# A change to a kernel

A Trainium2 kernel in raw Bass. Each change is traced through the code before it is run; then its result is given, and at the end why.

## The inputs

The reference program's inputs, by name, type and shape:

~~~text
x: float32 [32, 56, 128]
ctx_1024: float32 [32, 1500, 128]
L0_attn_w_qkv: float32 [384, 128]
L0_attn_w_proj: float32 [128, 128]
L0_attn_b_proj: float32 [128]
L0_xattn_wq: float32 [128, 128]
L0_xattn_wk: float32 [128, 128]
L0_xattn_wv: float32 [128, 128]
L0_xattn_w_proj: float32 [128, 128]
L0_xattn_b_proj: float32 [128]
L0_ffn_bn_gamma: float32 [128]
L0_ffn_bn_beta: float32 [128]
L0_ffn_w_q: float32 [2048, 128]
L0_ffn_keys_p: float32 [8, 32, 2, 128]
L0_ffn_down: float32 [8192, 128]
L0_ffn_up: float32 [8192, 128]
~~~

## The kernel

This version passes the check below. Parts that the changes do not touch are left out, as marked.

~~~python
import concourse.bass as bass
from concourse import mybir
from contextlib import ExitStack
F32 = mybir.dt.float32
F16 = mybir.dt.float16
U16 = mybir.dt.uint16
U32 = mybir.dt.uint32
ALU = mybir.AluOpType
ACT = mybir.ActivationFunctionType
AX = mybir.AxisListType
B, T, C = 32, 56, 128
CTX = 1500
HEADS, HD = 16, 8
NH, NK, TOPK = 8, 32, 8
TP = 64
PAIRS = B // 2
# ... lines 17 to 27 left out
TILE = 128
DUOS = TOK // (2 * TILE)
EXPERTS = NK * NK
U, V = 128, 8
HK = NH * TOPK
# ... lines 33 to 39 left out
PACK_A = [("wq", C), ("wqs", C), ("wk", C), ("wks", C), ("ident", C), ("wv", C), ("cos", 2 * TP), ("sin", 2 * TP),
          ("slot", 4), ("bias1", C), ("wproj", C), ("xwq", C), ("xwk", C), ("xwv", C), ("xproj", C),
          ("bias2", C), ("gamma", 1), ("beta", 1)]
ROW_GROUPS = ((0, 2), (2, 8), (8, PAIRS))
PACK_B = [("keys", 2 * NH * NK), ("down", EXPERTS), ("up", EXPERTS)]
def columns(pack):
    at, out = 0, {}
    for name, n in pack:
        out[name] = (at, at + n)
        at += n
    return out, at
class Chain:
    def __init__(self, eng, sem):
        self.eng, self.sem, self.base, self.n = eng, sem, 0, 0
    def did(self, ins):
        ins.then_inc(self.sem, 1)
        self.n += 1
        return ins
    def wait(self, but=0):
# ... lines 59 to 68 left out
def decoder_block(nc, x, zeros, ctx, ctx_t, pack_a, pack_b, pack_q, out):
# ... lines 70 to 72 left out
    with ExitStack() as stack:
# ... lines 74 to 81 left out
        def wb(name):
            return KB[:, cb[name][0]:cb[name][1]]
        ident = wa("ident")
        XA = sb("XA", [128, 4 * PAIRS * C])
        def xpart(n):
            return XA[:, n * PAIRS * C:(n + 1) * PAIRS * C].rearrange("p (a c) -> p a c", c=C)
        x0 = xpart(0)
        fwq = XA[:, 0:2 * NH * C]
        xl2T = XA[:, PAIRS * C:2 * PAIRS * C]
        x1 = xpart(2)
        q2T = XA[:, 3 * PAIRS * C:4 * PAIRS * C]
        xn_ = sb("xn", [128, PAIRS, C])
        x2 = sb("x2", [128, PAIRS, C])
# ... lines 95 to 101 left out
        A2 = sb("A2", [128, C])
        Wvp = sb("Wvp", [128, C])
        Wsim = sb("Wsim", [128, 2 * NH * NK])
        CTXF = 2 * NT * C
# ... lines 106 to 108 left out
        def take(n):
            at = used[0]
            used[0] += n
            assert used[0] <= ARENA, (used[0], ARENA)
            return AR[:, at:at + n]
# ... lines 114 to 124 left out
        xc = [take(C) for _ in range(2)]
# ... lines 126 to 133 left out
        att = take(C)
        attT = take(C)
# ... lines 136 to 149 left out
        xbn = sb("xbn", [128, 2, TILE])
        x2s = sb("x2s", [128, 2, TILE])
        val = sb("val", [128, 2, 2, NH, TOPK])
        idx = sb("idx", [128, 2, 2, NH, TOPK], U16)
        idf = sb("idf", [128, 2, 2, NH, TOPK])
        cand = sb("cand", [128, 2, NH, NCAND])
        cexp = sb("cexp", [128, NCAND, 2, NH])
        best = sb("best", [128, 2, NH, TOPK])
        pos = sb("pos", [128, 2, NH, TOPK], U16)
# ... lines 159 to 167 left out
        both = halves[:, :, :].rearrange("p n w -> p (n w)").bitcast(F32)
# ... lines 169 to 175 left out
        iota_c = sb("iota_c", [128, NCAND, HK], U16)
        res = sb("res", [128, 2, C])
        PS = stack.enter_context(nc.psum_tensor("PS", [128, 8, BANK], F32))
        ground = x2[:, 0:4, :].rearrange("p a c -> p (a c)")
        X_BANKS = (5, 5, 4, 4)
        Q_BANKS = (0, 4, 4, 4)
        HALF = PAIRS // 2
        P_BANKS = (5, 6, 3)
        O_BANK = 7
        def y_bank(p):
            return O_BANK if isinstance(p, int) and p == PAIRS - 1 else 4
        TURNS = ((1, 0, 0), (1, 1, 1), (1, 2, 2), (0, 0, 4), (0, 1, 5), (0, 2, 6), (1, 3, 3), (0, 3, 0))
        def bank(n, a=0, b=BANK):
            return PS[:, n, a:b]
        s = {n: sem(n) for n in (
            "pads_in x_in0 x_in1 x_in2 ka_in ka2_in kb_in out_done ctx0 ctx1 ctx2 ctx3 "
            "dve pool apart apart_pool zeros_done ground_done folded fold_copied "
            "ln1_var ln1_std xc_ready xcT_psum xcT_ready qk_psum rope_ready rot_q_ready s1_half kx_ready bias_added "
            "s1_psum s1_read v_psum vx_ready p1_ready p1T_psum p1T_ready o1_psum att_ready attT_psum attT_ready "
            "y1_psum x1_done "
# ... lines 196 to 202 stand in the diff
        def _(sp):
            sp.sem_inc(s["out_done"], 16)
            rows_out = out.rearrange("b t c -> (b t) c")
            for b in range(2):
                sp.dma_start(x0[b * TP + T:(b + 1) * TP, :, :], zeros).then_inc(s["pads_in"], 16)
            rows_in = x.rearrange("(a b) t c -> b t a c", b=2)
            def load_rows(n):
                half = slice(*ROW_GROUPS[n])
                for b in range(2):
                    sp.dma_start(x0[b * TP:b * TP + T, half, :], rows_in[b, :, half, :]).then_inc(s[f"x_in{n}"], 16)
            load_rows(0)
            load_rows(1)
            load_rows(2)
            sp.dma_start(KA[:, first_a:na], pack_a[:, first_a:na]).then_inc(s["ka2_in"], 16)
            def load(p):
                sp.dma_start(ring_rows[p % RING], ctx[p]).then_inc(s[f"ctx{p % RING}"], 16)
            def load_turned(p):
                n = p % TURNS_AHEAD
                sp.dma_start(turned_rows[n], ctx_t[p]).then_inc(s[f"cT_in{n}"], 16)
            for p in range(RING):
# ... lines 223 to 227 left out
            sp.dma_start(fwq, pack_q).then_inc(s["kb_in"], 16)
# ... lines 229 to 245 left out
        def _(pool):
            ch = Chain(pool, s["pool"])
            for n in range(2):
                ch.did(nc.gpsimd.memset(prob1[n][:, :, T:TP], 0.0))
                ch.did(nc.gpsimd.memset(vx[n], 0.0))
            ch.wait()
            for n in range(2):
                ch.did(nc.gpsimd.memset(vx[n][0:TP, :, :, 2 * HD:2 * HD + 1], 1.0))
            ch.wait()
            for n in range(2):
                ch.did(nc.gpsimd.memset(vx[n][TP:128, :, :, 2 * HD + 1:VW], 1.0))
# ... lines 257 to 273 left out
            ch.did(nc.gpsimd.memset(placed[:, :, :], 0.0))
            ch.did(nc.gpsimd.iota(iota_v[:, :, :], pattern=[[1, V], [0, TILE]], base=0, channel_multiplier=0))
            ch.did(nc.gpsimd.iota(iota_u[:, :], pattern=[[1, V]], base=0, channel_multiplier=0))
            for c0, c1, first in MARKED:
                ch.did(nc.gpsimd.iota(iota_c[:, c0:c1, :], pattern=[[1, c1 - c0], [0, HK]], base=first, channel_multiplier=0))
            ch.did(nc.gpsimd.tensor_copy(ident16[:, :], ident))
            ch.wait()
            pool.sem_inc(s["iota_done"], 1)
            pool.wait_ge(s["t_copied"], 12)
            nc.gpsimd.memset(hit[:, FULL:NCAND, :, :], 0.0).then_inc(s["iota_done"], 1)
            def numbers(i, t):
                pool.wait_ge(s["index_ready"], 2 * i + (t + 1))
                if t == 0 and not (isinstance(i, int) and i == 0):
                    pool.wait_ge(s["picks"], i)
                pool.sem_inc(s["apart_pool"], 1)
                ch.did(nc.gpsimd.tensor_scalar(idf[:, t, 0], idx[:, t, 0], float(NK), 0.0, ALU.mult, ALU.add))
                ch.did(nc.gpsimd.tensor_copy(idf[:, t, 1], idx[:, t, 1]))
                ch.wait()
                ch.did(nc.gpsimd.tensor_tensor(
                    cexp[:, :, t, :].rearrange("p (a b) h -> p a b h", b=4)[:, 0:4:3],
                    idf[:, t, 0, :, 0:1].rearrange("p h (a o) -> p a o h", o=1).to_broadcast([128, 2, 4, NH]),
                    idf[:, t, 1, :, :].rearrange("p h (a b) -> p a b h", a=2), ALU.add))
                for a0, na_, nb_, at in ((1, 1, 4, 4), (2, 2, 2, 8), (4, 4, 1, 16)):
                    ch.did(nc.gpsimd.tensor_tensor(
                        cexp[:, at:at + na_ * nb_, t, :].rearrange("p (a b) h -> p a b h", b=nb_),
                        idf[:, t, 0, :, a0:a0 + na_].rearrange("p h (a o) -> p a o h", o=1).to_broadcast([128, na_, nb_, NH]),
                        idf[:, t, 1, :, 0:nb_].rearrange("p h (o b) -> p o b h", o=1).to_broadcast([128, na_, nb_, NH]), ALU.add))
# ... lines 301 to 304 left out
            def experts(i, t):
                if t == 0:
                    pool.wait_ge(s["cand_ready"], 2 * i + 2)
                ch.wait()
                pool.wait_ge(s["hit_ready"], 2 * i + (t + 1))
                for c0, c1, k0 in ((0, FULL, 0), (FULL, NCAND, LATE)):
                    h4 = hit[:, c0:c1, t, :].rearrange("p c (h k) -> p c h k", h=NH)[:, :, :, k0:TOPK]
                    last = nc.gpsimd.tensor_tensor(h4, h4, cexp[:, c0:c1, t, :].rearrange("p c (h o) -> p c h o", o=1).to_broadcast([128, c1 - c0, NH, TOPK - k0]),
                                                   ALU.mult)
                last.then_inc(s["expert_ready"], 1)
            def mix(i, gated, tiles=2):
                pool.wait_ge(s["mix_copied"], 2 * i + 2)
                pool.wait_ge(s["h_done"], (V // 2) * (i + 1))
                if gated:
                    pool.wait_ge(s["cand_ready"], 2 * i + 5)
# ... lines 320 to 342 left out
        def within(p):
            return not isinstance(p, int) or 0 <= p < PAIRS
        def after(p, n):
            return not isinstance(p, int) or p >= n
        def before(i, n):
            return not isinstance(i, int) or i + n < DUOS
        def at(p, n):
            return isinstance(p, int) and p == n
# ... lines 351 to 363 left out
        def _(act):
# ... lines 365 to 375 left out
                act.wait_ge(s["s1_read"], p + 1)
                nc.scalar.activation(prob1[par][:, :, 0:T], prob1[par][:, :, 0:T], ACT.Exp, scale=HD ** -0.5).then_inc(s["p1_ready"], 1)
            def att_copy(p):
                act.wait_ge(s["attT_psum"], p + 1)
                nc.scalar.activation(attT, bank(7, 0, 128), ACT.Copy).then_inc(s["attT_ready"], 1)
            def values(p, par):
                act.wait_ge(s["v_psum"], p + 1)
                if after(p, 2):
                    act.wait_ge(s["o1_psum"], p - 1)
                for a in range(2):
                    r = slice(a * TP, (a + 1) * TP)
                    nc.scalar.activation(vx[par][r, :, :, a * HD:(a + 1) * HD], bank(5, 0, 128)[r].rearrange("p (b h d) -> p b h d", b=2, d=HD),
                                         ACT.Copy).then_inc(s["vx_ready"], 1)
            def row_copy(p, par):
                act.wait_ge(s["xcT_psum"], p + 1)
                nc.scalar.activation(xcT[par], bank(6, 256, 384), ACT.Copy).then_inc(s["xcT_ready"], 1)
            def prob_copy(p):
                for g in range(2):
                    act.wait_ge(s["p1T_psum"], 2 * p + (g + 1))
                    nc.scalar.activation(prob1T[:, 4 * g:4 * g + 4, :], bank(3 + g).rearrange("p (h n) -> p h n", h=4), ACT.Copy).then_inc(s["p1T_ready"], 1)
# ... lines 396 to 403 stand in the diff
                if at(p, PAIRS - 3):
                    act.wait_ge(s["folded"], 2)
                    for n, dst in enumerate((A2, Wvp)):
                        nc.scalar.activation(dst[:, :], bank(5, 256 + n * 128, 384 + n * 128), ACT.Copy).then_inc(s["fold_copied"], 1)
                if at(p, PAIRS - 2):
# ... lines 409 to 414 stand in the diff
                    row_copy(p + 2, par)
                if at(p, -2):
                    first_deviations(1)
                if at(p, 1):
                    first_deviations(2)
                if at(p, PAIRS - 1):
                    rows_copy(0)
                if within(p - 1):
                    prob_copy(p - 1)
            def deviations(p0, p1, n):
                act.wait_ge(s["ln_var"], n)
                nc.scalar.activation(rstd[:, p0:p1], veps[:, p0:p1], ACT.Sqrt).then_inc(s["ln_std"], 1)
            def rows_copy(g):
                act.wait_ge(s["t_psum"], g + 1)
                nc.scalar.activation(xl2T[:, g * BANK:(g + 1) * BANK], bank(X_BANKS[g]), ACT.Copy).then_inc(s["t_copied"], 1)
            def queries_copy(g):
                act.wait_ge(s["q2_psum"], g + 1)
                nc.scalar.activation(q2T[:, g * BANK:(g + 1) * BANK], bank(Q_BANKS[g]), ACT.Copy).then_inc(s["q2_copied"], 1)
            def prob_copies(p):
                for g in (0, 1):
                    act.wait_ge(s["p2T_psum"], NG * p + (g + 1))
                    nc.scalar.activation(prob2T[0:ROWS, g * TG:(g + 1) * TG, :],
                                         bank(P_BANKS[g])[0:ROWS, :].rearrange("p (t n) -> p t n", t=TG),
                                         ACT.Copy).then_inc(s["p2T_a"], 1)
# ... lines 439 to 442 left out
            def out_copy(p):
                act.wait_ge(s["o2T_psum"], p + 1)
                nc.scalar.activation(oT, bank(y_bank(p), 128, 256), ACT.Copy).then_inc(s["oT_ready"], 1)
# ... lines 446 to 450 left out
            queries_copy(1)
            exps(1, 1)
            def step(p, par):
                out_copy(p - 1)
                prob_copies(p)
                exps(p + 1, 1 - par)
            for p, last in ((1, rows_copy), (2, queries_copy), (3, rows_copy), (4, queries_copy)):
                step(p, p % 2)
                last(2 + (p - 1) // 2)
            with act.Fori(0, 2) as i:
                for j in range(4):
                    step(4 * i + (j + 5), (j + 5) % 2)
            step(13, 1)
            deviations(0, PAIRS - 4, 3)
            step(14, 0)
            prob_copies(15)
            out_copy(14)
            table_ahead(0, ACT.Sqrt)
            def token_copies(n0, n1):
                for n in range(n0, n1):
                    normal, g, b = TURNS[n]
# ... lines 472 to 487 stand in the diff
                nc.scalar.activation(xbn[:, t, :], xlT[:, bass.ds(i * 2 * TILE + t * TILE, TILE)], ACT.Identity,
                                     scale=bsc[:, 2:3], bias=bsc[:, 3:4]).then_inc(s["xbn_ready"], 1)
            def weights(i, t):
                act.wait_ge(s["best_ready"], 2 * i + (t + 1))
                if after(i, 1) and t == 0:
                    act.wait_ge(s["ew_psum"], i)
                nc.scalar.activation(weight[:, t, :].rearrange("p (h k) -> p h k", h=NH), best[:, t], ACT.Sigmoid).then_inc(s["weight_ready"], 1)
            def mix_copies(i, b0, b1):
                for b in range(b0, b1):
                    act.wait_ge(s["bank_spread"], 4 * i + (b + 1))
                    last = nc.scalar.activation(act_w[:, :, :, b * 32:(b + 1) * 32].rearrange("p t v n -> p (t v) n"),
                                                bank(b).rearrange("p (n w) -> p w n", w=2 * V), ACT.Copy, scale=1.0 / W_UP)
                last.then_inc(s["mix_copied"], 1)
            def weights_between(i):
                mix_copies(i, 0, 3)
                weights(i + 1, 1)
                mix_copies(i, 3, 4)
            def last_rows():
                act.wait_ge(s["out_done"], 16 * (DUOS - 1) + 16)
                for t in range(2):
                    act.wait_ge(s["out_psum"], DUOS + t)
                    nc.scalar.activation(res[:, t, :], bank(4 + t, 0, 128), ACT.Copy).then_inc(s["res_ready"], 1)
            def rows(i):
                act.wait_ge(s["out_psum"], i + 1)
                act.wait_ge(s["out_done"], 16 * i + 16)
                nc.scalar.activation(res[:, :, :], bank(7, 0, 256).rearrange("p (t c) -> p t c", t=2), ACT.Copy).then_inc(s["res_ready"], 1)
            def residual(i):
                for t in range(2):
                    last = nc.scalar.activation(x2s[:, t, :], x2T[:, bass.ds(i * 2 * TILE + t * TILE, TILE)], ACT.Copy)
# ... lines 517 to 521 left out
                                         bank(r).rearrange("p (v n) -> p v n", v=2), ACT.Gelu).then_inc(s["h_done"], 1)
            def expert_copies(i):
                act.wait_ge(s["ew_psum"], i + 1)
                nc.scalar.activation(eT[:, :, :], bank(6, 0, 128).rearrange("p (n o) -> p n o", o=1).to_broadcast([128, TILE, 2]), ACT.Copy)
                nc.scalar.activation(w_hi, bank(6, 128, 256), ACT.Copy, scale=W_UP).then_inc(s["ew_copied"], 1)
            def first_u(i):
                act.wait_ge(s["eu8_ready"], i + 1)
                nc.scalar.activation(pick_u[:, :, 0:V], eu8[:, :, :], ACT.Relu, scale=-1.0, bias=1.0)
                nc.scalar.activation(pick_u[:, :, U - V:U], eu8[:, :, :], ACT.Relu, bias=last_u[:, 0:1]).then_inc(s["first_u"], 1)
            def duo(i):
                if before(i, 2):
                    normed(i + 2, 0)
                expert_copies(i)
                if before(i, 1):
                    gelus(i + 1)
                first_u(i)
                if after(i, 1):
                    rows(i - 1)
                    residual(i)
                if before(i, 2):
                    normed(i + 2, 1)
# ... lines 543 to 551 stand in the diff
                weights(0, t)
            duo(0)
            with act.Fori(0, (DUOS - 3) // 2) as i:
                for j in range(2):
                    duo(2 * i + (1 + j))
            duo(DUOS - 2)
            duo(DUOS - 1)
            last_rows()
        @block.vector
        def _(dve):
            ch = Chain(dve, s["dve"])
            def aggregates(p0, p1):
                ch.wait()
                for p in range(p0, p1):
                    ch.did(nc.vector.bn_aggr(mv[:, p, :], stats[:, p, :]))
            def variances(done, p0=0, p1=PAIRS):
                ch.wait()
                nc.vector.tensor_scalar_add(veps[:, p0:p1], mv[:, p0:p1, 1], LN_EPS).then_inc(s[done], 1)
            def pair_stats(src, p):
                ch.did(nc.vector.bn_stats(stats[:, bass.ds(p, 1), :].rearrange("p o c -> p (o c)"), src[:, bass.ds(p, 1), :].rearrange("p o c -> p (o c)")))
            def inverse(p0, p1):
                ch.did(nc.vector.reciprocal(rstd[:, p0:p1], rstd[:, p0:p1]))
# ... lines 574 to 582 left out
            ch.did(nc.vector.memset(last_u[:, :], 2.0 - U))
# ... lines 584 to 586 left out
            def first_norm(n):
                a, z = ROW_GROUPS[n]
                dve.wait_ge(s[f"x_in{n}"], 32)
                for p in range(a, z):
                    ch.did(nc.vector.bn_stats(stats[:, p, :], x0[:, p, :]))
# ... lines 592 to 599 left out
            def normed(p, par):
                nc.vector.tensor_scalar(xc[par], x0[:, bass.ds(p, 1), :].rearrange("p o c -> p (o c)"), mv[:, bass.ds(p, 1), 0],
                                        rstd[:, bass.ds(p, 1)], ALU.subtract, ALU.mult).then_inc(s["xc_ready"], 1)
            def rotate(p, par):
# ... lines 604 to 612 left out
                ch.did(nc.vector.tensor_tensor(rot_k, rope[:, 128:256], rope[:, 384:512], ALU.add))
# ... lines 614 to 616 left out
            def softmax(p, par):
                dve.wait_ge(s["s1_psum"], p + 1)
                S = PS[:, 1:3, :].rearrange("p b (h k) -> p (b h) k", k=TP)[:, :, 0:T]
                ch.did(nc.vector.tensor_reduce(neg1[:, :], S, AX.X, ALU.max, negate=True))
# ... lines 621 to 623 left out
            def normalise1(p):
                dve.wait_ge(s["o1_psum"], p + 1)
                o = bank(6, 0, HEADS // 2 * VW).rearrange("p (h d) -> p h d", d=VW)
                ch.did(nc.vector.reciprocal(inv1[:, :].rearrange("p (h a) -> p h a", a=2), o[:, :, 2 * HD:VW]))
# ... lines 628 to 638 left out
            def maximum(p):
                dve.wait_ge(s["s2_psum"], p + 1)
                ch.did(nc.vector.tensor_reduce(max2[:, :], PS[:, 0:NG, 0:TG * ROWS], AX.XY, ALU.max))
                ch.wait()
                nc.vector.tensor_scalar_mul(nb2[:, :], max2[:, :], -0.25).then_inc(s["m2_ready"], 1)
            def step1(p, par):
                if at(p, PAIRS + 1):
                    maximum(0)
                if at(p, -1):
                    first_norm(1)
                    first_inverse(1)
                if within(p - 2):
                    normalise1(p - 2)
                if at(p, PAIRS - 1):
                    layer_norm(x1, 0, 4)
                if within(p + 1):
                    rotate(p + 1, 1 - par)
                if within(p + 3):
                    normed(p + 3, 1 - par)
                if within(p):
                    softmax(p, par)
                if at(p, 0):
                    first_norm(2)
                if at(p, AHEAD - 1):
                    first_inverse(2)
                if at(p, PAIRS - 3):
                    aggregates(0, HALF)
                    variances("ln_var", 0, HALF)
                if at(p, PAIRS - 2):
                    dve.wait_ge(s["ln_std"], 1)
                    inverse(0, HALF)
                if within(p - 2):
                    residual1(p - 2)
                if at(p, PAIRS - 1):
# ... lines 673 to 689 left out
            def second_bias(p0, p1):
                half = x1[:, p0:p1, :]
                dve.wait_ge(s["ln_done"], p1 // 4)
                ch.did(nc.vector.tensor_tensor(half, half, wa("bias2").rearrange("p (o c) -> p o c", o=1).to_broadcast([128, p1 - p0, C]), ALU.add))
# ... lines 694 to 734 left out
            def token_stats(g):
                dve.wait_ge(s["t_copied"], 4 + TURNS.index((1, g, g)) + 1)
                ch.did(nc.vector.bn_stats(bst[:, g, :], xlT[:, g * 448:(g + 1) * 448]))
            for g in range(2):
                token_stats(g)
            residual(15, 1)
            aggregates(PAIRS - 4, PAIRS)
            variances("ln_var", PAIRS - 4, PAIRS)
            token_stats(2)
            dve.wait_ge(s["ln_std"], 4)
            inverse(PAIRS - 4, PAIRS)
            layer_norm(x2, PAIRS - 4, PAIRS)
            token_stats(3)
            ch.wait()
            ch.did(nc.vector.bn_aggr(bmv[:, :], bst[:, :, :].rearrange("p a b -> p (a b)")))
            ch.wait()
            nc.vector.tensor_scalar_add(bsc[:, 0:1], bmv[:, 1:2], BN_EPS).then_inc(s["bn_var"], 1)
            dve.wait_ge(s["bn_std"], 1)
            ch.did(nc.vector.reciprocal(bsc[:, 0:1], bsc[:, 1:2]))
            ch.wait()
            ch.did(nc.vector.tensor_tensor(bsc[:, 2:3], bsc[:, 0:1], wa("gamma"), ALU.mult))
            ch.wait()
            ch.did(nc.vector.tensor_tensor(bsc[:, 0:1], bmv[:, 0:1], bsc[:, 2:3], ALU.mult))
            ch.wait()
# ... lines 759 to 777 stand in the diff
                for a0, na_, nb_, at in SPANS:
                    last = nc.vector.tensor_tensor(
                        cand[:, t, :, at:at + na_ * nb_].rearrange("p h (a b) -> p h a b", b=nb_),
                        v_t[:, 0, :, a0:a0 + na_].rearrange("p h (a o) -> p h a o", o=1).to_broadcast([128, NH, na_, nb_]),
                        v_t[:, 1, :, 0:nb_].rearrange("p h (o b) -> p h o b", o=1).to_broadcast([128, NH, na_, nb_]), ALU.add)
                    if at + na_ * nb_ < NCAND:
                        ch.did(last)
                last.then_inc(s["cand_ready"], 1)
                places(0, 2, NH)
                places(1, 0, NH)
                ch.wait(but=2 * NH - 2)
                dve.wait_ge(s["cand_ready"], 2 * i + (t + 1))
                dve.sem_inc(s["apart"], 1)
                for h in range(NH):
                    ch.did(nc.vector.max(best[:, t, h, :], cand[:, t, h, :]))
                ch.wait(but=NH)
                dve.sem_inc(s["sim_read"], 1)
                dve.sem_inc(s["index_ready"], 1)
                for half in range(2):
                    ch.wait_apart(s["apart"], but=NH // 2)
                    if half:
                        dve.sem_inc(s["best_ready"], 1)
                    for h in range(half * NH // 2, (half + 1) * NH // 2):
                        ch.did(nc.vector.max_index(pos[:, t, h, :], best[:, t, h, :], cand[:, t, h, :]))
            def mark(i, t, but=0):
# ... lines 803 to 808 left out
                nc.vector.tensor_tensor(
                    hit[:, FULL:NCAND, t, :].rearrange("p c (h k) -> p c h k", h=NH)[:, :, :, LATE:TOPK],
                    pos[:, t].rearrange("p (o h) k -> p o h k", o=1)[:, :, :, LATE:TOPK].to_broadcast([128, NCAND - FULL, NH, TOPK - LATE]),
                    iota_c[:, FULL:NCAND, :].rearrange("p c (h k) -> p c h k", h=NH)[:, :, :, LATE:TOPK], ALU.is_equal).then_inc(s["hit_ready"], 1)
            def parts(i):
                dve.wait_ge(s["ew_copied"], i + 1)
                ch.did(nc.vector.scalar_tensor_tensor(w_lo, bank(6, 128, 256), W_UP, w_hi, ALU.mult, ALU.subtract))
                ch.did(nc.vector.tensor_single_scalar(ev[:, :], eT[:, :, 0], V - 1, op=ALU.bitwise_and))
                ch.did(nc.vector.tensor_single_scalar(eu[:, :, :], eT[:, :, :], V.bit_length() - 1, op=ALU.logical_shift_right))
            def words(pairs):
                return pairs.bitcast(U32)
            def picks(i):
# ... lines 821 to 824 left out
                ch.did(nc.vector.tensor_tensor(pick_v[:, :, :], ev[:, :].rearrange("p (o n) -> p o n", o=1).to_broadcast([128, V, TILE]),
# ... lines 826 to 830 left out
                for t in range(2):
                    r = slice(t * HK, (t + 1) * HK)
                    ch.did(nc.vector.tensor_tensor(placed[r, t * V:(t + 1) * V, :], pick_v[r, :, :],
# ... lines 834 to 836 left out
                for h in range(parts_of):
                    n = slice(h * TILE // parts_of, (h + 1) * TILE // parts_of)
                    for a in range(1, U // V - 1):
                        last = nc.vector.tensor_single_scalar(pick_u[:, n, a * V:(a + 1) * V], eu8[:, n, :], a * V, op=ALU.is_equal)
                        if a < U // V - 2:
                            ch.did(last)
# ... lines 843 to 859 left out
            dve.wait_ge(s["hit_ready"], 2 * DUOS)
            dve.sem_inc(s["apart"], 1)
            for c0, c1, k0 in ((0, FULL, 0), (FULL, NCAND, LATE)):
                h4 = hit[:, c0:c1, 1, :].rearrange("p c (h k) -> p c h k", h=NH)[:, :, :, k0:TOPK]
                last = nc.vector.tensor_tensor(h4, h4, cexp[:, c0:c1, 1, :].rearrange("p c (h o) -> p c h o", o=1).to_broadcast([128, c1 - c0, NH, TOPK - k0]),
                                               ALU.mult)
            last.then_inc(s["expert_ready"], 1)
# ... lines 867 to 872 left out
            for b in range(4):
                dve.wait_ge(s["bank_spread"], 4 * (DUOS - 1) + b + 1)
                for t in range(2):
                    n0 = (DUOS - 1) * 2 * TILE + t * TILE + b * 32
                    last = nc.vector.scalar_tensor_tensor(
                        act_w[:, t, :, b * 32:(b + 1) * 32], bank(b).rearrange("p (n t v) -> p t v n", t=2, v=V)[:, t], 1.0 / W_UP,
                        gelu[:, :, n0:n0 + 32], ALU.mult, ALU.mult)
# ... lines 880 to 884 left out
        def _(pe):
            mm = nc.tensor.matmul
            one = dict(start=True, stop=True)
            def keep_busy(n):
                for _ in range(n):
                    mm(bank(7), ground[:, 0:128], ground, **one)
# ... lines 891 to 893 left out
            def projections(p, par):
# ... lines 895 to 897 left out
                for n, w in enumerate(("wq", "wk", "wqs", "wks")):
                    last = mm(bank(0, n * 128, n * 128 + 128), wa(w), xcT[par], **one)
# ... lines 900 to 905 left out
            def values(p, par):
                if after(p, 1):
                    pe.wait_ge(s["vx_ready"], 2 * p)
                for b in range(2):
                    for a in range(2):
                        last = mm(bank(5, b * 64, b * 64 + 64)[a * TP:(a + 1) * TP, :], xcT[par][:, b * TP:(b + 1) * TP],
                                  wa("wv")[:, a * 64:a * 64 + 64], **one)
# ... lines 913 to 918 left out
            def scores1(p, par, half):
# ... lines 920 to 926 left out
                for b in range(2):
                    for g in (half, half + 2):
                        r = slice(32 * g, 32 * g + 32)
                        o = PS[b * TP:(b + 1) * TP, 1 + g // 2, (g % 2) * 256:(g % 2) * 256 + 256].rearrange("p (h k) -> p h k", k=TP)[:, :, 0:T]
                        last = mm(o, rot_q[par][r, b * TP:(b + 1) * TP], kx[par][r, :, b * TP:b * TP + T], **one)
# ... lines 932 to 935 left out
            def project1(p):
                pe.wait_ge(s["attT_ready"], p + 1)
                mm(bank(7, 128, 256), attT, wa("wproj"), **one).then_inc(s["y1_psum"], 1)
            def prob_transposes(p, par):
                pe.wait_ge(s["p1_ready"], p + 1)
                for h in range(HEADS // 2):
                    last = nc.tensor.transpose(bank(3 + h // 4, (h % 4) * 128, (h % 4) * 128 + 128),
                                               prob1[par][:, 2 * h:2 * h + 2, :].rearrange("p h k -> p (h k)"), ident)
                    if h % 4 == 3:
                        last.then_inc(s["p1T_psum"], 1)
            def products1(p, par):
                pe.wait_ge(s["xcT_ready"], min(p + 4, PAIRS) if isinstance(p, int) else p + 4)
                pe.wait_ge(s["vx_ready"], 2 * p + 2)
                for h in range(HEADS // 2):
                    if h % 4 == 0:
                        pe.wait_ge(s["p1T_ready"], 2 * p + (1 + h // 4))
                    for b in range(2):
                        last = mm(bank(6, h * VW, (h + 1) * VW)[b * TP:(b + 1) * TP, :],
                                  prob1T[:, h, b * TP:(b + 1) * TP], vx[par][:, b, h, :], **one)
                last.then_inc(s["o1_psum"], 1)
            def fold_projections():
                mm(bank(5, 256, 384), wa("xwq"), wa("xwk"), **one).then_inc(s["folded"], 1)
# ... lines 958 to 967 stand in the diff
                    pe.wait_ge(s["vx_ready"], 2 * PAIRS)
                elif g == 1:
                    pe.wait_ge(s["t_copied"], 1)
                else:
                    pe.wait_ge(s["x2_done"], 2 * g - 2)
                for a in range(4):
                    last = nc.tensor.transpose(bank(X_BANKS[g], a * 128, a * 128 + 128), xn_[:, 4 * g + a, :], ident)
                last.then_inc(s["t_psum"], 1)
            def queries(g):
                pe.wait_ge(s["t_copied"], g + 1)
                if g == 0:
                    pe.wait_ge(s["fold_copied"], 2)
                elif g == 1:
                    pe.wait_ge(s["p1T_ready"], 2 * PAIRS)
                else:
                    pe.wait_ge(s["x2_done"], 2 * g - 1)
                mm(bank(Q_BANKS[g]), A2[:, :], xl2T[:, g * BANK:(g + 1) * BANK], **one).then_inc(s["q2_psum"], 1)
            def step(p, par):
                if at(p, 1):
                    pe.wait_ge(s["ka2_in"], 16)
                if at(p, PAIRS - 3):
                    fold_projections()
                if within(p + 1):
                    projections(p + 1, 1 - par)
                if within(p):
                    scores1(p, par, 0)
                if within(p - 2):
                    turn1(p - 2)
                if within(p + 2):
                    turn_rows(p + 2, par)
                if at(p, -1):
                    keep_busy(2)
                if within(p):
                    scores1(p, par, 1)
                if at(p, 0) or at(p, 1):
# ... lines 1003 to 1012 stand in the diff
                    values(p + 1, 1 - par)
                if within(p - 1):
                    products1(p - 1, 1 - par)
                if at(p, PAIRS - 1):
                    queries(0)
                if at(p, PAIRS):
                    turn_four(1)
            def scores(p, groups):
                n = p % TURNS_AHEAD
                if groups[0] == 0:
                    pe.wait_ge(s["q2_copied"], p // 4 + 1)
                    pe.wait_ge(s[f"cT_in{n}"], 16 * (p // TURNS_AHEAD + 1))
                    if p:
                        pe.wait_ge(s["p2_ready"], p)
                    else:
                        pe.wait_ge(s["s1_read"], PAIRS)
                for g in groups:
                    for b in range(2):
                        last = mm(PS[b * TP:(b + 1) * TP, g, 0:TG * ROWS], q2T[:, p * 128 + b * TP:p * 128 + (b + 1) * TP], ctxT[n][:, b, g, :], **one)
                if groups[-1] == NG - 1:
                    last.then_inc(s["s2_psum"], 1)
# ... lines 1034 to 1041 left out
            def sums(p):
                slot = p % RING
                pe.wait_ge(s[f"ctx{slot}"], 16 * (p // RING + 1))
                for g in range(NG):
                    if g < 2:
                        pe.wait_ge(s["p2T_a"], 2 * p + (g + 1))
                    else:
                        pe.wait_ge(s["p2T_d"], p + 1)
                    for t in range(g * TG, (g + 1) * TG):
                        for b in range(2):
                            last = mm(bank(O_BANK, 0, 128)[b * TP:(b + 1) * TP, :], prob2T[0:ROWS, t, b * TP:(b + 1) * TP],
                                      ring[slot][0:ROWS, b, t, :], start=t == 0, stop=t == NT - 1)
                last.then_inc(s["o2_psum"], 1)
            def turn(p):
                pe.wait_ge(s["o2_ready"], p + 1)
                if p:
                    pe.wait_ge(s["x2_done"], p + 1)
                if p in (0, 2, 4):
                    pe.wait_ge(s["q2_copied"], 2 + p // 2)
                elif p in (1, 3):
                    pe.wait_ge(s["t_copied"], 3 + p // 2)
                nc.tensor.transpose(bank(y_bank(p), 128, 256), o2, ident).then_inc(s["o2T_psum"], 1)
            def project(p):
# ... lines 1065 to 1071 stand in the diff
            pe.wait_ge(s["x1_done"], PAIRS)
            sums(0)
            for p in range(1, PAIRS - 1):
                scores(p + 1, (0,))
                turn(p - 1)
                scores(p + 1, (1, 2))
                project(p - 1)
                prob_turns(p)
                sums(p)
                if p in (1, 3):
                    turn_four(2 + p // 2)
                elif p in (2, 4):
                    queries(1 + p // 2)
            prob_turns(PAIRS - 1)
            turn(PAIRS - 2)
            sums(PAIRS - 1)
            project(PAIRS - 2)
            def token_turns(n0, n1):
                for n in range(n0, n1):
                    normal, g, b = TURNS[n]
                    if normal:
                        pe.wait_ge(s["ln_done"], 4 + g + 1)
                    elif b == y_bank(PAIRS - 2):
                        pe.wait_ge(s["x2_done"], PAIRS)
                    elif g == 3:
                        pe.wait_ge(s["x2_done"], PAIRS + 1)
                        pe.wait_ge(s["t_copied"], 4 + 1)
                    for a in range(4):
                        last = nc.tensor.transpose(bank(b, a * 128, a * 128 + 128), (xn_ if normal else x2)[:, 4 * g + a, :], ident)
                    last.then_inc(s["t_psum"], 1)
            token_turns(0, 2)
            turn(15)
            token_turns(2, 4)
            project(15)
            token_turns(4, 6)
            pe.wait_ge(s["x2_done"], PAIRS + 1)
            fold_keys(0, 8)
# ... lines 1109 to 1116 stand in the diff
                    pe.wait_ge(s["mix_copied"], 2 * i - 2)
                elif i == 1:
                    pe.wait_ge(s["h_done"], V // 2)
                for r in range(V // 2):
                    for k in range(2):
                        v = 2 * r + k
                        last = mm(bank(r, k * 256, k * 256 + 256), wb("down")[:, v * U:(v + 1) * U],
                                  xlT[:, bass.ds(i * 2 * TILE, 2 * TILE)], **one)
                    last.then_inc(s["h_psum"], 1)
# ... lines 1126 to 1131 stand in the diff
                if after(i, 1):
                    pe.wait_ge(s["ew_read"], i)
                nc.tensor.transpose(bank(6, 128, 256), weight[:, :, :].rearrange("p t k -> p (t k)"), ident)
            def expert_transposes(i):
                pe.wait_ge(s["expert_ready"], 2 * i + 2)
                for n in range(NCAND):
                    last = mm(bank(6, 0, 128), hit[:, n, :, :].rearrange("p t k -> p (t k)"), ident16[:, :], start=n == 0, stop=n == NCAND - 1)
                last.then_inc(s["ew_psum"], 1)
            def spread(i):
                pe.wait_ge(s["picks"], i + 1)
                pe.wait_ge(s["first_u"], i + 1)
                final = not before(i, 1)
                if after(i, 1):
                    pe.wait_ge(s["mix_copied"], 2 * i)
                pe.wait_ge(s["h_done"], (V // 2) * (i + 2) if before(i, 1) else (V // 2) * DUOS)
                for n in range(TILE):
                    if final and n == TILE // 2:
                        pe.wait_ge(s["picks"], i + 2)
                    o = bank(n // 32, (n % 32) * 16, (n % 32) * 16 + 16)
                    mm(o, pick_u[:, n, :], b_hi[:, :, n], start=True, stop=False)
                    last = mm(o, pick_u[:, n, :], b_lo[:, :, n], start=False, stop=True)
                    if n % 32 == 31:
                        last.then_inc(s["bank_spread"], 1)
            def gather(i):
                pe.wait_ge(s["x2s_ready"], i + 1)
                pe.wait_ge(s["res_ready"], i + 1)
                for t in range(2):
                    o = bank(7, t * 128, t * 128 + 128) if before(i, 1) else bank(4 + t, 0, 128)
                    mm(o, x2s[:, t, :], ident, start=True, stop=False)
# ... lines 1161 to 1164 left out
                    for v in range(V):
                        last = mm(o, act_w[:, t, v, :], wb("up")[:, v * C:(v + 1) * C], start=False, stop=v == V - 1)
# ... lines 1167 to 1206 left out
def kernel(**inputs):
# ... lines 1208 to 1212 left out
    swapped = qkv.reshape(3 * C // 2, 2, C)[:, ::-1].reshape(3 * C, C)
    rows_u = np.concatenate([np.arange(U - V), np.arange(U - V, U)[::-1]])
    row = lambda b: np.broadcast_to(b[None, :], (128, C))
    cols = {
        "wq": qkv[:C].T, "wqs": swapped[:C].T, "wk": qkv[C:2 * C].T, "wks": swapped[C:2 * C].T,
        "wv": qkv[2 * C:].reshape(HEADS // 2, 2, HD, C).transpose(1, 0, 2, 3).reshape(C, C).T,
# ... lines 1219 to 1222 left out
        "keys": a["L0_ffn_keys_p"].transpose(3, 2, 0, 1).reshape(C, -1),
        "down": a["L0_ffn_down"][:EXPERTS].reshape(U, V, C)[rows_u].transpose(2, 1, 0).reshape(C, -1),
        "up": a["L0_ffn_up"][:EXPERTS].reshape(U, V * C)[rows_u],
        **constants(),
    }
    ctx = np.zeros((PAIRS, 128, 2, NT * C), np.float32)
    ctx[:, :ROWS] = a["ctx_1024"].reshape(PAIRS, 2, ROWS, NT * C).transpose(0, 2, 1, 3)
    ctx = ctx.reshape(PAIRS, 128, 2 * NT * C)
    arrays = {
        "x": np.ascontiguousarray(a["x"]), "zeros": np.zeros((TP - T, PAIRS, C), np.float32), "ctx": ctx,
        "ctx_t": np.ascontiguousarray(a["ctx_1024"].reshape(PAIRS, 2, ROWS, NT, C).transpose(0, 4, 1, 3, 2).reshape(PAIRS, C, 2 * CTX)),
        "pack_a": np.ascontiguousarray(np.concatenate([cols[n] for n, _ in PACK_A], axis=1)),
        "pack_b": np.ascontiguousarray(np.concatenate([cols[n] for n, _ in PACK_B], axis=1)),
        "pack_q": np.ascontiguousarray(a["L0_ffn_w_q"].reshape(2 * NH, C, C).transpose(1, 0, 2).reshape(C, -1)),
# ... lines 1237 to 1239 left out
    out = nc.dram_tensor("out", (B, T, C), F32, kind="ExternalOutput").ap()
# ... lines 1241 to 1243 left out
~~~

## The check

Each version is built for the chip and then run in the instruction-level simulator with its race detector on. The run must end, and the outputs must be finite and agree with the reference within bounds. A version can fail by a data race, a semaphore race, a deadlock, NaN or inf, wrong values, a read of memory that it has not written, or a refusal by the build. The simulator fills memory that was never written with NaN and refuses most reads of bytes that still belong to an earlier tile.

## Change 1, to the kernel above

~~~diff
--- before.py
+++ after.py
@@ -196,7 +196,7 @@
             "ln_var ln_std ln_done t_psum t_copied q2_psum q2_copied "
             "cT_in0 cT_in1 cT_in2 s2_psum m2_ready p2_ready p2T_psum p2T_a p2T_d o2_psum o2_ready o2T_psum oT_ready y2_psum x2_done "
             "bn_var bn_std bn_ready h_psum h_done iota_done "
-            "xbn_ready sim_psum sim_read best_ready weight_ready index_ready hit_ready cand_ready expert_ready "
+            "xbn_ready sim_half sim_psum sim_read best_ready weight_ready index_ready hit_ready cand_ready expert_ready "
             "x2s_ready ew_psum ew_copied ew_read eu8_ready first_u picks bank_spread mix_copied mixed last_cexp last_mixed out_psum res_ready").split()}
         block = stack.enter_context(nc.Block())
         @block.sync
@@ -396,8 +396,6 @@
             def step1(p, par):
                 if within(p - 1):
                     softmax(p - 1, 1 - par)
-                if at(p, PAIRS):
-                    queries_copy(0)
                 if at(p, PAIRS + 1):
                     act.wait_ge(s["o1_psum"], PAIRS)
                     exps(0, 0)
@@ -409,6 +407,8 @@
                     deviations(0, HALF, 1)
                 if within(p - 2):
                     att_copy(p - 2)
+                if at(p, PAIRS):
+                    queries_copy(0)
                 if within(p):
                     values(p, par)
                 if within(p + 2):
@@ -472,16 +472,17 @@
                     act.wait_ge(s["t_psum"], 4 + n + 1)
                     nc.scalar.activation((xlT if normal else x2T)[:, g * 448:(g + 1) * 448].rearrange("p (a t) -> p a t", t=T),
                                          bank(b).rearrange("p (a t) -> p a t", t=TP)[:, :, 0:T], ACT.Copy).then_inc(s["t_copied"], 1)
+            def key_rows(a):
+                act.wait_ge(s["folded"], 3 + a)
+                nc.scalar.activation(Wsim[:, a * 256:(a + 1) * 256], bank(7 if a == 0 else 1, a * 256, a * 256 + 256), ACT.Copy).then_inc(s["fold_copied"], 1)
             token_copies(0, 2)
             out_copy(15)
             token_copies(2, 6)
             deviations(PAIRS - 4, PAIRS, 4)
+            key_rows(0)
             token_copies(6, 7)
             act.wait_ge(s["bn_var"], 1)
             nc.scalar.activation(bsc[:, 1:2], bsc[:, 0:1], ACT.Sqrt).then_inc(s["bn_std"], 1)
-            act.wait_ge(s["folded"], 3)
-            nc.scalar.activation(Wsim[:, :], bank(7), ACT.Copy).then_inc(s["fold_copied"], 1)
-            token_copies(7, 8)
             act.wait_ge(s["bn_ready"], 1)
             def normed(i, t):
                 act.wait_ge(s["sim_psum"], 2 * i + (t + 1))
@@ -543,9 +544,12 @@
                 if before(i, 1):
                     weights(i + 1, 0)
                     weights_between(i)
-            for n in range(2):
-                for t in range(2):
-                    normed(n, t)
+            normed(0, 0)
+            key_rows(1)
+            normed(0, 1)
+            token_copies(7, 8)
+            for t in range(2):
+                normed(1, t)
             residual(0)
             gelus(0)
             for t in range(2):
@@ -759,19 +763,25 @@
             nc.vector.tensor_tensor(bsc[:, 3:4], wa("beta"), bsc[:, 0:1], ALU.subtract).then_inc(s["bn_ready"], 1)
             dve.sem_inc(s["sim_read"], 2)
             def best_keys(i, t):
-                dve.wait_ge(s["sim_psum"], 2 * i + (2 + t + 1))
+                halved = isinstance(i, int) and i == 0 and t == 0
+                if halved:
+                    dve.wait_ge(s["sim_half"], 1)
+                else:
+                    dve.wait_ge(s["sim_psum"], 2 * i + (2 + t + 1))
                 if after(i, 1):
                     dve.wait_ge(s["expert_ready"], 2 * i + (t - 1))
                     dve.wait_ge(s["weight_ready"], 2 * i + (t - 1))
                 dve.sem_inc(s["apart"], 1)
                 v_t, i_t = val[:, t], idx[:, t]
-                sim = bank(4 + t).rearrange("p (a h k) -> p a h k", a=2, h=NH)
+                sims = [bank(6 if halved and a else 4 + t).rearrange("p (a h k) -> p a h k", a=2, h=NH)[:, a] for a in range(2)]
                 def places(a, h0, h1):
                     for h in range(h0, h1):
-                        ch.did(nc.vector.max_index(i_t[:, a, h, :], v_t[:, a, h, :], sim[:, a, h, :]))
+                        ch.did(nc.vector.max_index(i_t[:, a, h, :], v_t[:, a, h, :], sims[a][:, h, :]))
                 for a in range(2):
+                    if halved and a:
+                        dve.wait_ge(s["sim_psum"], 2 * i + (2 + t + 1))
                     for h in range(NH):
-                        ch.did(nc.vector.max(v_t[:, a, h, :], sim[:, a, h, :]))
+                        ch.did(nc.vector.max(v_t[:, a, h, :], sims[a][:, h, :]))
                 ch.wait_apart(s["apart"], but=NH)
                 places(0, 0, 2)
                 ch.wait(but=2)
@@ -958,10 +968,11 @@
                 mm(bank(5, 384, 512), wa("xwv"), wa("xproj"), **one).then_inc(s["folded"], 1)
             def fold_keys(n0, n1):
                 pe.wait_ge(s["kb_in"], 32)
+                if n0:
+                    pe.wait_ge(s["t_copied"], 4 + 2)
                 for n in range(n0, n1):
-                    last = mm(bank(7, n * NK, (n + 1) * NK), fwq[:, n * C:(n + 1) * C], wb("keys")[:, n * NK:(n + 1) * NK], **one)
-                if n1 == 2 * NH:
-                    last.then_inc(s["folded"], 1)
+                    last = mm(bank(7 if n < NH else 1, n * NK, (n + 1) * NK), fwq[:, n * C:(n + 1) * C], wb("keys")[:, n * NK:(n + 1) * NK], **one)
+                last.then_inc(s["folded"], 1)
             def turn_four(g):
                 pe.wait_ge(s["ln_done"], g + 1)
                 if g == 0:
@@ -1003,10 +1014,14 @@
                     keep_busy(2)
                 if at(p, PAIRS - 1):
                     turn_four(0)
-                if within(p - 2):
+                if at(p, PAIRS + 1):
+                    scores(1, (0, 1, 2))
+                if within(p - 2) and not at(p, PAIRS):
                     project1(p - 2)
                 if within(p - 1):
                     prob_transposes(p - 1, 1 - par)
+                if at(p, PAIRS):
+                    project1(p - 2)
                 if at(p, PAIRS):
                     scores(0, (0, 1, 2))
                 if within(p + 1):
@@ -1065,7 +1080,6 @@
                 pe.wait_ge(s["oT_ready"], p + 1)
                 mm(bank(y_bank(p), 256, 384), oT, Wvp[:, :], **one).then_inc(s["y2_psum"], 1)
             self_attention(pe, step)
-            scores(1, (0, 1, 2))
             pe.wait_ge(s["t_copied"], 2)
             prob_turns(0)
             queries(1)
@@ -1109,8 +1123,7 @@
             token_turns(6, 7)
             fold_keys(8, 2 * NH)
             token_turns(7, 8)
-            pe.wait_ge(s["fold_copied"], 3)
-            pe.wait_ge(s["t_copied"], 12)
+            pe.wait_ge(s["t_copied"], 11)
             pe.sem_inc(s["sim_psum"], 2)
             def hidden(i):
                 if not (isinstance(i, int) and i < 2):
@@ -1126,6 +1139,11 @@
             def key_scores(i, t):
                 pe.wait_ge(s["xbn_ready"], 2 * i + (t + 1))
                 pe.wait_ge(s["sim_read"], 2 * i + (t + 1))
+                if isinstance(i, int) and i == 0 and t == 0:
+                    for a in range(2):
+                        pe.wait_ge(s["fold_copied"], 3 + a)
+                        mm(bank(4 + 2 * a, a * 256, a * 256 + 256), xbn[:, t, :], Wsim[:, a * 256:(a + 1) * 256], **one).then_inc(s["sim_half" if a == 0 else "sim_psum"], 1)
+                    return
                 mm(bank(4 + t), xbn[:, t, :], Wsim[:, :], **one).then_inc(s["sim_psum"], 1)
             def weight_transpose(i):
                 pe.wait_ge(s["weight_ready"], 2 * i + 2)
~~~

### Trace

1. The diff, in order.
- Semaphore list: `sim_half` is added.
- ACT `step1`: at p=16, `queries_copy(0)` (reads bank 0, writes q2T) moves behind `att_copy(14)`.
- ACT tail: `key_rows(a)` copies bank 7 cols 0:256 or bank 1 cols 256:512 into halves of Wsim. The whole-bank copy of bank 7 goes, and `token_copies(7, 8)` moves.
- ACT prologue: normed(0,0), key_rows(1), normed(0,1), token_copies(7,8), normed(1,t).
- DVE `best_keys(0,0)`: a=0 reads bank 4, a=1 reads bank 6. It waits on `sim_half`, then `sim_psum`.
- PE `fold_keys`: n≥8 goes to bank 1 behind `t_copied` 6, and each call increments `folded`.
- PE `step`: `project1(14)` moves behind `prob_transposes(15)`, and `scores(1)` moves into step 17.
- PE tail: waits on `fold_copied` 3 and `t_copied` 12 go; `t_copied` 11 stands there.
- PE `key_scores(0,0)`: two half matmuls into banks 4 and 6.

2. Step 16, PE against ACT. PE runs turn1(14), prob_transposes(15), project1(14), scores(0). ACT runs softmax(15), att_copy(14), queries_copy(0), prob_copy(15). Could this form a cycle? `prob_transposes(15)` needs `p1_ready` 16, the first ACT item. `att_copy(14)` needs `attT_psum` 15, from turn1(14), which PE issues earlier in the step. `queries_copy(0)` needs `q2_psum` 1, from step 15. `scores(0)` needs `q2_copied` 1, which needs nothing later on PE. No cycle. Bank 0 is rewritten only behind that `q2_copied` wait.

3. Banks 3 and 4 under the earlier prob_transposes(15): their last reader is prob_copy(14). `products1(14)` in PE step 15 already waited for `p1T_ready` 2*14+2 = 30. Closed by that wait.

4. Step 17, `scores(1, (0, 1, 2))` now precedes project1(15). Its `p2_ready` 1 comes from exps(0,0). ACT issues that after `o1_psum` 16 (products1(15), PE step 16) and ahead of att_copy(15). The maximum it needs comes from `maximum(0)`, first in DVE step 17, fed by scores(0) in PE step 16. project1(15) then waits for `attT_ready` 16, which ACT reaches after exps(0,0). No loop of waits, and banks 0 to 2 are overwritten only after `p2_ready`.

5. `folded` and `fold_copied`. The two early folds give `folded` 2; fold_keys(0,8) gives 3 and fold_keys(8,16) gives 4. `key_rows(0)` waits for 3 and `key_rows(1)` for 4. The copies take `fold_copied` from 2 to 3 and 4. Columns: n=0..7 fill bank 7, 0:256; n=8..15 fill bank 1, n*32 = 256..512. Both match the copy ranges, and all of Wsim is written.

6. Bank 1 reuse. TURNS n=1 is (1,1,1), so the token copy reading bank 1 is the second, giving `t_copied` 4+2 = 6. `pe.wait_ge(s["t_copied"], 4 + 2)` covers it. While ACT reads bank 7 for key_rows(0), PE writes bank 3, then bank 1, then bank 0. The Trainium skill's PSUM page warns that two engines in one bank and quadrant collide even at disjoint addresses; here the banks differ.

7. Progress of the tail. ACT reaches key_rows(0) after deviations 4, whose variances come from DVE after residual(15,1). PE reaches fold_keys(0,8) after `x2_done` 17, which does not need key_rows(0). token_turns(6,7) needs `ln_done` 8, fed by DVE after `ln_std` 4, which ACT has already given. token_copies(6,7) brings `t_copied` to 11. PE passes 11 and adds 2 to `sim_psum`, so normed(0,0) passes. key_scores(0,0) takes `xbn_ready` 1 and `fold_copied` 3, then 4, and key_rows(1) follows normed(0,0) on ACT. No deadlock.

8. Split scores. `mm(bank(4 + 2 * a, a * 256, a * 256 + 256)...)` writes bank 4 cols 0:256 and bank 6 cols 256:512. `sims[0]` reads slice a=0 of bank 4; `sims[1]` reads slice a=1 of bank 6. The ranges agree. `sim_half` becomes 1, then `sim_psum` 3, exactly what `2 * i + (2 + t + 1)` needs. normed(1,0) waits for `sim_psum` 3, so xbn[:,0] is overwritten after both halves are consumed. key_scores(0,1) gives 4. Bank 6 earlier held TURNS n=5, whose copy gives `t_copied` 10, below the waited 11. Later bank 6 writes in `weight_transpose(0)` need `weight_ready` 2, which follows DVE's `best_ready`. DVE releases `best_ready` after its index reads. Closed.

9. What did the removed `t_copied` 12 protect? TURNS[7] is (0,3,0): PE transposes into bank 0, and token_copies(7,8) reads bank 0 and raises `t_copied` to 12. `hidden(0)` writes banks r = 0..3 through `mm(bank(r, k * 256, ...))`, two matmuls per bank. Its printed waits are `mix_copied` for i≥2 and `h_done` for i==1. For i=0 there is none. In the old version the wait for 12 stood ahead of every call of hidden.

10. Does anything now take its place? ACT's order is normed(0,0) giving `xbn_ready` 1, key_rows(1), normed(0,1) giving 2, token_copies(7,8) giving `t_copied` 12, then normed(1,0) giving 3. PE's key_scores(0,0) and (0,1) wait for `xbn_ready` 1 and 2, both increments of instructions before the bank 0 read. `fold_copied` 4 is also earlier, so bank 1 is protected after key_scores(0,0) but bank 0 is not. A hidden(0) issued after those two would start its r=0 matmul with the copy of bank 0 unfinished. Only `xbn_ready` 3, in key_scores(1,0), would cover bank 0.

11. The call order on PE is in the lines left out. key_scores(1,0) also needs `sim_read` 3, and DVE starts that count at 2 and raises it only after the best_keys(0,0) searches. Placing it ahead of hidden(0) would hold hidden(0) behind that work. The printed text of hidden(0) itself contains no closing wait, so safety rests wholly on that unseen order.

12. Pool's `t_copied` 12 wait before the memset of `hit` is unchanged, and ACT still delivers 12 without depending on Pool. residual(0) follows the copy on ACT.

13. Weighing. Counts, columns, the deadlock paths and the split bank 6 scores hold. The one opening is PE's hidden(0) write of bank 0 against ACT's delayed token copy of bank 0, after the lowered wait. The expected failure is an unordered PSUM access. It is not certain, because a call order with key_scores(1,0) first would close it.

Verdict before the run: it fails with a data race (chance of passing: 45 in 100).

### Result

The version passed the check. It also gave the right result on a Trainium2 chip.

## Why change 1 passed

A near version failed with a data race:

~~~text
PsumBankConflict: PSUM bank conflict (core 0): PE WRITE(PS) and the earlier Activation READ(PS) both use PSUM bank 7, partitions 0-31, and nothing orders them: the earlier instruction is Activation instruction #203 and engine PE is only synchronized with Activation instructions through #202.
Prior Instruction I-814 : ACT Activation wait:S[folded]>=3 out=[dt.float32@Wsim_set:[[512, 128], [1, 256]]] in=[dt.float32@PS_set+3584:[[4096, 128], [1, 256]], 0, 1, 0] func=ActivationFunctionType.Copy  update:S[fold_copied]++1
[cut]
~~~

From that version to this one (the hunks that bear on the fault; 2 others are left out):

~~~diff
--- before.py
+++ after.py
@@ -475,5 +475,5 @@
             def key_rows(a):
                 act.wait_ge(s["folded"], 3 + a)
-                nc.scalar.activation(Wsim[:, a * 256:(a + 1) * 256], bank(7, a * 256, a * 256 + 256), ACT.Copy).then_inc(s["fold_copied"], 1)
+                nc.scalar.activation(Wsim[:, a * 256:(a + 1) * 256], bank(7 if a == 0 else 1, a * 256, a * 256 + 256), ACT.Copy).then_inc(s["fold_copied"], 1)
             token_copies(0, 2)
             out_copy(15)
@@ -969,6 +969,8 @@
             def fold_keys(n0, n1):
                 pe.wait_ge(s["kb_in"], 32)
+                if n0:
+                    pe.wait_ge(s["t_copied"], 4 + 2)
                 for n in range(n0, n1):
-                    last = mm(bank(7, n * NK, (n + 1) * NK), fwq[:, n * C:(n + 1) * C], wb("keys")[:, n * NK:(n + 1) * NK], **one)
+                    last = mm(bank(7 if n < NH else 1, n * NK, (n + 1) * NK), fwq[:, n * C:(n + 1) * C], wb("keys")[:, n * NK:(n + 1) * NK], **one)
                 last.then_inc(s["folded"], 1)
             def turn_four(g):
~~~

The place most easily broken is the half-by-half copy of the folded keys. `key_rows(0)` reads bank 7, columns 0:256, on `folded` 3, after which PE continues to `fold_keys(8, 2 * NH)`.

In the near version that call still wrote bank 7, at columns 256:512. The message names Activation #203, with `folded` >= 3 and source `PS_set+3584` (7 * 512, bank 7), which is `key_rows(0)`. PE was synchronized only through #202. The message as printed does not identify the PE write. Between the two folds PE only runs `token_turns(6, 7)`, which writes bank 3, so the next PE write to bank 7 is the first matmul of `fold_keys(8, 2 * NH)`. The columns are disjoint; the message's rule is per bank and partitions. The Trainium skill's PSUM page agrees that a different address in the same bank and quadrant still collides.

This version sends the second half to bank 1 with `bank(7 if n < NH else 1, ...)`, and the copy follows with `bank(7 if a == 0 else 1, ...)`. Bank 1's earlier reader is the token copy of TURNS[1]. `pe.wait_ge(s["t_copied"], 4 + 2)` orders it before the write. `key_rows(1)` waits for `folded` 4, and the first PE use of each Wsim half waits for `fold_copied` 3 and 4.

In the passing kernel before the change, one copy of all of bank 7 waited for `folded` 3, which then rose only after all sixteen matmuls.

The trace in hindsight. Steps 5, 6 and 8 closed the real risks correctly. Step 13 went wrong. Steps 9 and 10 rightly found that the printed `hidden(0)` has no wait for `t_copied` 12, and that `xbn_ready` 3 would cover bank 0. Step 11 then said, correctly, "safety rests wholly on that unseen order", but step 13 turned this into "The expected failure is an unordered PSUM access", assuming an early `hidden(0)` that no printed line shows.

The printed ACT order leans the other way: `token_copies(7, 8)` stands directly before `normed(1, t)`, so `pe.wait_ge(s["xbn_ready"], 2 * i + (t + 1))` in `key_scores(1, 0)` also covers the bank 0 read. ACT issues both `normed(1, t)` before `gelus(0)`, too. That fits a PE order with `key_scores(1, 0)` ahead of `hidden(0)`, which is likely the protection, but the PE calls are in lines left out and do not confirm it. The pass shows only that the checker found bank 0 ordered. An early `hidden(0)` was not run.

Step 6 named the per-bank rule but did not single out the move to bank 1 as the decisive line.

To carry over. When one PSUM copy is split so that it starts before the remaining matmuls and nothing orders those matmuls behind it, check that they write another bank (or at least another quadrant), not merely other columns, and that a wait covers that bank's previous reader. When a wait is lowered, a later semaphore step from the same in-order engine may still cover the removed one.
